# Linear attention in the second layer: reordered stages on TensorE, ScalarE and VectorE, with the pair copies split in two

A Trainium2 kernel in raw Bass, reviewed for correctness before it was run.

## The reference

~~~python
import numpy as np
import jax
import jax.numpy as jnp
def _softmax(x, axis=-1):
    return jax.nn.softmax(x, axis=axis)
def _gelu(x):
    return jax.nn.gelu(x, approximate=True)
def _silu(x):
    return jax.nn.silu(x)
def _sigmoid(x):
    return jax.nn.sigmoid(x)
def _layernorm(x, axis=-1, eps=1e-05):
    m = jnp.mean(x, axis=axis, keepdims=True)
    v = jnp.var(x, axis=axis, keepdims=True)
    return (x - m) / jnp.sqrt(v + eps)
def _scatter_add(tgt, idx, src, axis=0):
    return tgt.at[idx].add(src)
def _segment_sum(src, seg, n):
    return jax.ops.segment_sum(src, seg, n)
kernel_name = 'mk_macaron_d2_jaxref_r4_87f14c'
def setup_inputs(seed: int=0):
    np.random.seed(seed)
    _w = jnp.asarray
    def _L0_attn_setup():
        import jax, jax.numpy as jnp
        import numpy as np
        D_MODEL = 256
        NUM_HEADS = 16
        HEAD_DIM = D_MODEL // NUM_HEADS
        key = jax.random.key(seed)
        k_x, k_qkv, k_o = jax.random.split(key, 3)
        B, L = (2, 512)
        x = jax.random.normal(k_x, (B, L, D_MODEL), dtype=jnp.float32)
        s = 1.0 / np.sqrt(D_MODEL)
        W_qkv = jax.random.uniform(k_qkv, (3 * D_MODEL, D_MODEL), dtype=jnp.float32, minval=-s, maxval=s)
        W_o = jax.random.uniform(k_o, (D_MODEL, D_MODEL), dtype=jnp.float32, minval=-s, maxval=s)
        return {'x': x, 'W_qkv': W_qkv, 'W_o': W_o}
    _L0_attn_in = _L0_attn_setup()
    def _L0_ffn_setup():
        import jax, jax.numpy as jnp
        import numpy as np
        H = 256
        I = 1024
        E = 4
        LN_EPS = 1e-12
        def _layer_norm(x, gamma, beta, eps=LN_EPS):
            mu = jnp.mean(x, axis=-1, keepdims=True)
            var = jnp.mean(jnp.square(x - mu), axis=-1, keepdims=True)
            return (x - mu) * jax.lax.rsqrt(var + eps) * gamma + beta
        key = jax.random.key(seed)
        ks = jax.random.split(key, 8)
        B, S = (4, 128)
        scale = 0.02
        return {'hidden_states': jax.random.normal(ks[0], (B, S, H), jnp.float32), 'W_router': jax.random.normal(ks[1], (H, E), jnp.float32) * scale, 'W1': jax.random.normal(ks[2], (E, H, I), jnp.float32) * scale, 'b1': jax.random.normal(ks[3], (E, I), jnp.float32) * scale, 'Wo': jax.random.normal(ks[4], (I, H), jnp.float32) * scale, 'bo': jax.random.normal(ks[5], (H,), jnp.float32) * scale, 'ln_gamma': jnp.ones((H,), jnp.float32), 'ln_beta': jnp.zeros((H,), jnp.float32)}
    _L0_ffn_in = _L0_ffn_setup()
    def _L1_attn_setup():
        import jax, jax.numpy as jnp
        import numpy as np
        H = 16
        def _kernel(x, gamma, beta):
            mean = x.mean(axis=-1, keepdims=True)
            std = jnp.std(x, axis=-1, ddof=1, keepdims=True)
            xn = (x - mean) / (std + 1e-06)
            return jnp.square(gamma * xn + beta)
        key = jax.random.key(seed)
        ks = jax.random.split(key, 9)
        B, T, C = (2, 512, 256)
        x = jax.random.normal(ks[0], (B, T, C), jnp.float32)
        Wqkv = jax.random.normal(ks[1], (C, 3 * C), jnp.float32) * 0.02
        bqkv = jnp.zeros((3 * C,), jnp.float32)
        gamma_q = jax.random.uniform(ks[2], (C,), jnp.float32)
        beta_q = jax.random.uniform(ks[3], (C,), jnp.float32)
        gamma_k = jax.random.uniform(ks[4], (C,), jnp.float32)
        beta_k = jax.random.uniform(ks[5], (C,), jnp.float32)
        Wo = jax.random.normal(ks[6], (C, C), jnp.float32) * 0.02
        bo = jnp.zeros((C,), jnp.float32)
        return {'x': x, 'Wqkv': Wqkv, 'bqkv': bqkv, 'gamma_q': gamma_q, 'beta_q': beta_q, 'gamma_k': gamma_k, 'beta_k': beta_k, 'Wo': Wo, 'bo': bo}
    _L1_attn_in = _L1_attn_setup()
    def _L1_ffn_setup():
        import jax, jax.numpy as jnp
        import numpy as np
        BLOCK = 16
        _GRID = jnp.array([0.0, 0.5, 1.0, 1.5, 2.0, 3.0, 4.0, 6.0], dtype=jnp.float32)
        _MID = jnp.array([0.25, 0.75, 1.25, 1.75, 2.5, 3.5, 5.0], dtype=jnp.float32)
        def fp4_quant_dequant(x):
            shape = x.shape
            xb = x.reshape(shape[:-1] + (shape[-1] // BLOCK, BLOCK))
            scale = jnp.max(jnp.abs(xb), axis=-1, keepdims=True) / 6.0
            scale = jnp.maximum(scale, jnp.float32(1e-12))
            xn = xb / scale
            idx = jnp.searchsorted(_MID, jnp.abs(xn))
            q = _GRID[idx] * jnp.sign(xn) * scale
            return q.reshape(shape)
        def fp4_linear(x, w):
            xq = fp4_quant_dequant(x)
            wq = fp4_quant_dequant(w)
            return jnp.einsum('bsk,nk->bsn', xq, wq)
        key = jax.random.key(seed)
        k1, k2, k3, k4 = jax.random.split(key, 4)
        H, I = (256, 704)
        x = jax.random.normal(k1, (4, 1024, H), dtype=jnp.float32)
        w_gate = jax.random.normal(k2, (I, H), dtype=jnp.float32) * 0.02
        w_up = jax.random.normal(k3, (I, H), dtype=jnp.float32) * 0.02
        w_down = jax.random.normal(k4, (H, I), dtype=jnp.float32) * 0.02
        return {'x': x, 'w_gate': w_gate, 'w_up': w_up, 'w_down': w_down}
    _L1_ffn_in = _L1_ffn_setup()
    _d = {'L0_attn_x': _L0_attn_in['x'], 'L0_attn_W_qkv': _L0_attn_in['W_qkv'], 'L0_attn_W_o': _L0_attn_in['W_o'], 'L0_ffn_W_router': _L0_ffn_in['W_router'], 'L0_ffn_W1': _L0_ffn_in['W1'], 'L0_ffn_b1': _L0_ffn_in['b1'], 'L0_ffn_Wo': _L0_ffn_in['Wo'], 'L0_ffn_bo': _L0_ffn_in['bo'], 'L0_ffn_ln_gamma': _L0_ffn_in['ln_gamma'], 'L0_ffn_ln_beta': _L0_ffn_in['ln_beta'], 'L1_attn_Wqkv': _L1_attn_in['Wqkv'], 'L1_attn_bqkv': _L1_attn_in['bqkv'], 'L1_attn_gamma_q': _L1_attn_in['gamma_q'], 'L1_attn_beta_q': _L1_attn_in['beta_q'], 'L1_attn_gamma_k': _L1_attn_in['gamma_k'], 'L1_attn_beta_k': _L1_attn_in['beta_k'], 'L1_attn_Wo': _L1_attn_in['Wo'], 'L1_attn_bo': _L1_attn_in['bo'], 'L1_ffn_w_gate': _L1_ffn_in['w_gate'], 'L1_ffn_w_up': _L1_ffn_in['w_up'], 'L1_ffn_w_down': _L1_ffn_in['w_down']}
    _x0 = _d['L0_attn_x']
    _d['L0_attn_x'] = jax.random.normal(jax.random.fold_in(jax.random.key(seed), 1), (4, 1024, 256), dtype=_x0.dtype)
    del _x0
    return _d
def reference(L0_attn_x, L0_attn_W_qkv, L0_attn_W_o, L0_ffn_W_router, L0_ffn_W1, L0_ffn_b1, L0_ffn_Wo, L0_ffn_bo, L0_ffn_ln_gamma, L0_ffn_ln_beta, L1_attn_Wqkv, L1_attn_bqkv, L1_attn_gamma_q, L1_attn_beta_q, L1_attn_gamma_k, L1_attn_beta_k, L1_attn_Wo, L1_attn_bo, L1_ffn_w_gate, L1_ffn_w_up, L1_ffn_w_down):
    def _L0_attn_ref(x, W_qkv, W_o):
        import jax, jax.numpy as jnp
        import numpy as np
        D_MODEL = 256
        NUM_HEADS = 16
        HEAD_DIM = D_MODEL // NUM_HEADS
        B, L, D = x.shape
        H, dk = (NUM_HEADS, HEAD_DIM)
        qkv = (x @ W_qkv.T).reshape(B, L, 3, H, dk)
        q = qkv[:, :, 0].transpose(0, 2, 1, 3)
        k = qkv[:, :, 1].transpose(0, 2, 1, 3)
        v = qkv[:, :, 2].transpose(0, 2, 1, 3)
        scale = 1.0 / np.sqrt(dk).astype(np.float32)
        attn = jnp.einsum('bhqd,bhkd->bhqk', q, k) * scale
        causal = jnp.tril(jnp.ones((L, L), dtype=bool))
        attn = jnp.where(causal, attn, -jnp.inf)
        attn = jax.nn.softmax(attn, axis=-1)
        y = jnp.einsum('bhqk,bhkd->bhqd', attn, v)
        y = y.transpose(0, 2, 1, 3).reshape(B, L, D)
        return y @ W_o.T
    def _L0_ffn_ref(hidden_states, W_router, W1, b1, Wo, bo, ln_gamma, ln_beta):
        import jax, jax.numpy as jnp
        import numpy as np
        H = 256
        I = 1024
        E = 4
        LN_EPS = 1e-12
        def _layer_norm(x, gamma, beta, eps=LN_EPS):
            mu = jnp.mean(x, axis=-1, keepdims=True)
            var = jnp.mean(jnp.square(x - mu), axis=-1, keepdims=True)
            return (x - mu) * jax.lax.rsqrt(var + eps) * gamma + beta
        B, S, _ = hidden_states.shape
        x = hidden_states.reshape(-1, H)
        logits = x @ W_router
        expert_idx = jnp.argmax(logits, axis=-1)
        h = jnp.einsum('th,ehi->tei', x, W1) + b1
        h = jax.nn.gelu(h, approximate=False)
        onehot = jax.nn.one_hot(expert_idx, E, dtype=x.dtype)
        intermediate = jnp.einsum('te,tei->ti', onehot, h)
        y = intermediate @ Wo + bo + x
        y = _layer_norm(y, ln_gamma, ln_beta)
        return y.reshape(B, S, H)
    def _L1_attn_ref(x, Wqkv, bqkv, gamma_q, beta_q, gamma_k, beta_k, Wo, bo):
        import jax, jax.numpy as jnp
        import numpy as np
        H = 16
        def _kernel(x, gamma, beta):
            mean = x.mean(axis=-1, keepdims=True)
            std = jnp.std(x, axis=-1, ddof=1, keepdims=True)
            xn = (x - mean) / (std + 1e-06)
            return jnp.square(gamma * xn + beta)
        B, T, C = x.shape
        D = C // H
        qkv = x @ Wqkv + bqkv
        q, k, v = jnp.split(qkv, 3, axis=2)
        kerq = _kernel(q, gamma_q, beta_q)
        kerk = _kernel(k, gamma_k, beta_k)
        kerq = kerq.reshape(B, T, H, D).transpose(0, 2, 1, 3)
        kerk = kerk.reshape(B, T, H, D).transpose(0, 2, 1, 3)
        vh = v.reshape(B, T, H, D).transpose(0, 2, 1, 3)
        kv = jnp.cumsum(jnp.einsum('bhtf,bhtg->bhtfg', kerk, vh), axis=2)
        out = jnp.einsum('bhtf,bhtfg->bhtg', kerq, kv)
        Z = 1.0 / (jnp.einsum('bhtf,bhtf->bht', kerq, jnp.cumsum(kerk, axis=2)) + 1e-06)
        out = out * Z[..., None]
        out = out.transpose(0, 2, 1, 3).reshape(B, T, C)
        return out @ Wo + bo
    def _L1_ffn_ref(x, w_gate, w_up, w_down):
        import jax, jax.numpy as jnp
        import numpy as np
        BLOCK = 16
        _GRID = jnp.array([0.0, 0.5, 1.0, 1.5, 2.0, 3.0, 4.0, 6.0], dtype=jnp.float32)
        _MID = jnp.array([0.25, 0.75, 1.25, 1.75, 2.5, 3.5, 5.0], dtype=jnp.float32)
        def fp4_quant_dequant(x):
            shape = x.shape
            xb = x.reshape(shape[:-1] + (shape[-1] // BLOCK, BLOCK))
            scale = jnp.max(jnp.abs(xb), axis=-1, keepdims=True) / 6.0
            scale = jnp.maximum(scale, jnp.float32(1e-12))
            xn = xb / scale
            idx = jnp.searchsorted(_MID, jnp.abs(xn))
            q = _GRID[idx] * jnp.sign(xn) * scale
            return q.reshape(shape)
        def fp4_linear(x, w):
            xq = fp4_quant_dequant(x)
            wq = fp4_quant_dequant(w)
            return jnp.einsum('bsk,nk->bsn', xq, wq)
        gate = fp4_linear(x, w_gate)
        y = fp4_linear(x, w_up)
        h = jax.nn.silu(gate) * y
        return fp4_linear(h, w_down)
    x = L0_attn_x
    x = x + 0.5 * _L0_ffn_ref(_layernorm(x, axis=-1), L0_ffn_W_router, L0_ffn_W1, L0_ffn_b1, L0_ffn_Wo, L0_ffn_bo, L0_ffn_ln_gamma, L0_ffn_ln_beta)
    x = x + _L0_attn_ref(_layernorm(x, axis=-1), L0_attn_W_qkv, L0_attn_W_o)
    x = x + 0.5 * _L0_ffn_ref(_layernorm(x, axis=-1), L0_ffn_W_router, L0_ffn_W1, L0_ffn_b1, L0_ffn_Wo, L0_ffn_bo, L0_ffn_ln_gamma, L0_ffn_ln_beta)
    x = x + 0.5 * _L1_ffn_ref(_layernorm(x, axis=-1), L1_ffn_w_gate, L1_ffn_w_up, L1_ffn_w_down)
    x = x + _L1_attn_ref(_layernorm(x, axis=-1), L1_attn_Wqkv, L1_attn_bqkv, L1_attn_gamma_q, L1_attn_beta_q, L1_attn_gamma_k, L1_attn_beta_k, L1_attn_Wo, L1_attn_bo)
    x = x + 0.5 * _L1_ffn_ref(_layernorm(x, axis=-1), L1_ffn_w_gate, L1_ffn_w_up, L1_ffn_w_down)
    return x
_drawn_inputs = setup_inputs
def setup_inputs(seed=0):
    import zlib
    import numpy as np
    out = dict(_drawn_inputs(seed))
    spreads = {'L0_ffn_ln_gamma': (1.0, 0.2),
     'L0_ffn_ln_beta': (0.0, 0.1),
     'L1_attn_bqkv': (0.0, 0.505),
     'L1_attn_bo': (0.0, 0.1)}
    factors = {'L0_ffn_b1': 8.0,
     'L0_ffn_bo': 4.505,
     'L1_attn_Wqkv': 8.0,
     'L1_attn_gamma_q': 8.0,
     'L1_attn_beta_q': 8.0,
     'L1_attn_gamma_k': 8.0,
     'L1_attn_beta_k': 8.0,
     'L1_attn_Wo': 3.249,
     'L1_ffn_w_gate': 3.93,
     'L1_ffn_w_up': 3.756,
     'L1_ffn_w_down': 3.721}
    for name, (base, spread) in spreads.items():
        noise = np.random.default_rng([zlib.crc32(name.encode()), seed]).standard_normal(out[name].shape)
        drawn = base * np.exp(spread * noise) if base else spread * noise
        out[name] = jnp.asarray(drawn.astype(out[name].dtype))
    for name, factor in factors.items():
        out[name] = (out[name] * factor).astype(out[name].dtype)
    return out
~~~

## The kernel before

This version passed the check below.

Parts that the change does not touch are left out, as marked.

~~~python
from contextlib import ExitStack
import concourse.bass as bass
from concourse import mybir
F32 = mybir.dt.float32
BF16 = mybir.dt.bfloat16
I32 = mybir.dt.int32
U32 = mybir.dt.uint32
ALU = mybir.AluOpType
ACT = mybir.ActivationFunctionType
AX = mybir.AxisListType
P = 128
BATCH, SEQ, D = 4, 1024, 256
TOKENS = BATCH * SEQ
TILES = TOKENS // P
BT = SEQ // P
KD = D // P
HEADS, HD = 16, 16
HG = 4
GROUPS = HEADS // HG
ITS = BATCH * GROUPS
EXPERTS, INNER = 4, 1024
KI = INNER // P
SLOTS = TILES + EXPERTS - 1
FI = 704
KF = -(-FI // P)
BLOCK = 16
LN_EPS = 1e-5
MOE_EPS = 1e-12
NEG = -1e30
QROWS, KROWS = (0, 0, 1, 1, 0, 2), (0, 1, 0, 1, 2, 0)
SROWS = HD * len(QROWS)
REGION = P + TOKENS
FIRST_TILES = 12
FIRST_SLOTS = FIRST_TILES - EXPERTS + 1
STEPS = 4
LEAD = FIRST_TILES + 16
HOP = 3
# ... lines 38 to 105 left out
WEIGHT_LOADS = 3
# ... lines 107 to 173 left out
def route(nc, st, sem, tag, ctx, psT, psY, psA, psL, psFirst, area=None):
# ... lines 175 to 180 left out
    MOMENTS, CHOICE, HIT, PLACED = 3, 7, 2, 4
    COUNTED, ADDED_UP, POSITIONED, LISTED, NUMBERED = 1, 2, 3, 4, 5
    COUNTS1, FILLED, MARKED1 = 1, 9, 11
    COUNTS2, BEGUN, MARKED2, SPREAD = 2, 14, 16, 19
    G = 4
    AHEAD = 3
    NG = TILES // G
    GE = G * EXPERTS
    FQ = FIRST_TILES * EXPERTS
    sb = lambda n, s, d=F32: ctx.enter_context(nc.sbuf_tensor(tag + n, s, d))
# ... lines 191 to 195 left out
    J = 5 if after_attention else 0
# ... lines 197 to 214 left out
    XN = st.V
# ... lines 216 to 234 left out
    def vector(dve):
# ... lines 236 to 239 left out
        def join(t, p):
            dve.wait_ge(projected, t + 1)
            dve.tensor_tensor(st.X[:, t, :], psA[:, 0:D], st.X[:, t, :], ALU.add).then_inc(joined, 1)
        def measure(t, p):
            g = t // G
            c, i = moment_chain.at(g), g % AHEAD
# ... lines 246 to 304 left out
    def scalar(act):
        def norm(t, p):
            i = t // G % AHEAD
            act.wait_ge(shifted, t // G + 1)
            act.activation(XN[:, t, :], st.X[:, t, :], ACT.Identity,
                           bias=shift[i][:, p:p + 1], scale=rstd[i][:, p:p + 1]).then_inc(normed, 1)
        def evacuate(t, p):
            act.wait_ge(turned, t + 1)
            reuse(act, logit, t)
            act.activation(xnT[p % 2].rearrange("p k q -> p (k q)"), psT[:, 0:D],
                           ACT.Copy).then_inc(evacuated, 1)
        def evacuate_y(t, p):
            act.wait_ge(yturned, t + 1)
            reuse(act, projected, t)
# ... lines 319 to 335 left out
    def tensor(pe):
        def turn_y(t, p):
            reuse(pe, yevac, t, back=1)
            for k in range(KD):
                mm = pe.transpose(psY[:, k * P:(k + 1) * P], st.V[:, t, k * P:(k + 1) * P], st.ident[:])
            mm.then_inc(yturned, 1)
        def project(t, p):
# ... lines 343 to 347 left out
            mm.then_inc(projected, 1)
        def turn(t, p):
            pe.wait_ge(normed, t + 1)
            reuse(pe, evacuated, t, back=1)
# ... lines 352 to 383 left out
        if not after_attention:
            pe.wait_ge(st.router_loaded, 16)
        return [(1, project), (0, turn_y)] * after_attention + [(J + 7, turn), (J + 8, router), (J + 13, count_up, G)]
    def first_order_tensor(pe):
        def count(t, p):
# ... lines 389 to 532 left out
    FIRST_AT, LAST_AT, WEIGHTS_AT = J + FIRST_TILES + 9, J + TILES + 9, J + 12
# ... lines 534 to 545 left out
def experts(nc, st, sem, tag, ctx, r, psT, psH, psY, fp4=None, ring=TILES):
# ... lines 547 to 552 left out
    OUT, SCALE, UP, ROWED = 5, 2, 2, 25
    GATHERED = 4
    landed = [sem(tag + f"landed{i}") for i in (0, 1)]
    sb = lambda n, s, d=F32: ctx.enter_context(nc.sbuf_tensor(tag + n, s, d))
# ... lines 557 to 598 left out
    def tensor(pe):
        def turn(t, p):
            pe.wait_ge(x_in[p], 8 * (t - p) + 16)
            reuse(pe, evacuated, t, back=1)
            if fp4:
# ... lines 604 to 606 left out
                if piece_of(t) is not None:
                    fp4.turn(pe, piece_of(t), psT)
            for k in range(KD):
                mm = pe.transpose(psT[:, k * P:(k + 1) * P], xs[p][:, k * P:(k + 1) * P], st.ident[:])
# ... lines 611 to 623 left out
        def down_proj(t, p, half):
# ... lines 625 to 633 left out
            if half == UP - 1:
                mm.then_inc(down, 1)
        return [(0, turn), (1, lambda t, p: up_proj(t, p, 0)), (1.25, lambda t, p: up_proj(t, p, 1)),
                (2.5, lambda t, p: down_proj(t, p, 0)), (2.75, lambda t, p: down_proj(t, p, 1))]
    def scalar(act):
        def evacuate(t, p):
            act.wait_ge(turned, t + 1)
            reuse(act, up, t, UP)
# ... lines 642 to 645 left out
        def activate(t, p):
            act.wait_ge(set_bias, t + 1)
            reuse(act, down, t)
            for half in range(UP):
# ... lines 650 to 653 left out
                ins.then_inc(gelu, 1)
        return [(0, evacuate), (1.5, activate)]
    def vector(dve):
        chain = Chain(dve, out, OUT, st.pause[:])
# ... lines 658 to 665 left out
        def finish(t, p):
# ... lines 667 to 674 left out
            c.end()
        def norm(t, p):
            dve.wait_ge(rooted, t + 1)
            normalize(dve, y[p][:], y[p][:], moments[p][:], rstd[p][:]).then_inc(normed, 1)
# ... lines 679 to 722 left out
        return ([(0, quantize_weights)] * (fp4 is not None) + [(0, take_bias), (r.done_at + 1, place_results), (3, finish),
                (3.75, norm)] + [(3.75, set_spare_rows)] * (fp4 is None))
    def gpsimd(pool):
        chain = Chain(pool, scaled, SCALE)
# ... lines 727 to 768 left out
def queries_keys_values(nc, st, sem, tag, ctx, psT, psQ, psV, arrived, joined, measured_at, free):
    names = "moment rooted normed turned evacuated qk high rest cut v v_out".split()
    moment, rooted, normed, turned, evacuated, qk, high, rest, cut, v_ready, v_out = (sem(tag + n) for n in names)
    G = 4
    NG = TILES // G
    CH = 2 * D // P
    FIRST_BATCH = BT // G
    assert NG - FIRST_BATCH == len(QROWS)
    stored = [sem(tag + f"stored{c}") for c in range(CH)]
    MOMENTS = 3
    sb = lambda n, s, d=F32: ctx.enter_context(nc.sbuf_tensor(tag + n, s, d))
# ... lines 780 to 788 left out
    def normalize_vector(dve):
        chain = Chain(dve, moment, MOMENTS, st.pause[:])
        def measure(t, p):
            g, i = t // G, t // G % 2
            c = chain.at(g)
# ... lines 794 to 809 left out
            c.end()
        def norm(t, p):
            g, i = t // G, t // G % 2
            dve.wait_ge(rooted, g + 1)
            for j in range(G):
                normalize(dve, st.V[:, t + j, :], st.X[:, t + j, :], moments[i][:, j, :],
                          rstd[i][:, j:j + 1]).then_inc(normed, 1)
        return [(measured_at, measure, G), (lambda t: measured_at(t) + 1, norm, G)]
    def normalize_gpsimd(pool):
        def root(t, p):
# ... lines 820 to 864 left out
    def tensor(pe):
        def turn(g, p):
            if g == 0:
                pe.wait_ge(*free[0])
# ... lines 869 to 876 left out
        def project(g, p):
# ... lines 878 to 880 left out
            for c in range(CH):
# ... lines 882 to 894 left out
                mm.then_inc(v_ready, 1)
        return [(0, turn), (1, project)]
    def scalar(act):
        def evacuate(g, p):
            reuse(act, v_ready, g, G)
            for j in range(G):
# ... lines 901 to 904 left out
        def take(g, p):
            for c in range(CH):
# ... lines 907 to 911 left out
                act.activation(st.V[:, g * G + c, :], psV[c % 2][:, 0:D], ACT.Copy).then_inc(v_out, 1)
        return [(0, evacuate), (1, take)]
    def end(sp):
        for s in stored:
# ... lines 916 to 918 left out
def first_layer_phase(nc, st, sem):
    RING = 8
    with ExitStack() as ctx:
        ps = lambda n: ctx.enter_context(nc.psum_tensor("b_" + n, [P, 512], F32))
        T, H0, H1, Y, RT, RY, RA, RL = (ps(n) for n in "T H0 H1 Y RT RY RA RL".split())
        st.gathered = ctx.enter_context(nc.sbuf_tensor("b_gathered", [P, RING, D], F32))
# ... lines 925 to 951 left out
def attention_phase(nc, st, sem, tag):
# ... lines 953 to 956 left out
    KROW = SROWS + 2
    MAX = 4
    RING = 3
    LEAD = 9
    LAG = 3
    HALF = BT // 2
# ... lines 963 to 974 left out
    S, E = len(s_pieces), len(e_pieces)
# ... lines 976 to 979 left out
    def order(it):
# ... lines 981 to 986 left out
        for j in range(E if it < ITS else 8):
# ... lines 988 to 994 left out
            for kt in range(BT):
                due = last_e[kt] + LAG
                if due < E and j == due and it < ITS:
                    yield "weigh", it, kt
                elif due >= E and j == due - E and it > 0:
                    yield "weigh", it - 1, kt
            if j == last_e[HALF - 1] + LAG + 2 and it < ITS:
                yield "out", it, 0
            if j == last_e[BT - 1] + LAG - E + 2 and it > 0:
                yield "out", it - 1, 1
            if j == last_e[HALF - 1] + LAG + 5 and it < ITS:
                yield "turn", it, 0
            if j == last_e[BT - 1] + LAG - E + 5 and it > 0:
                yield "turn", it - 1, 1
    def whole():
        for it in range(-1, ITS + 1):
            yield from order(it)
    s_place = {w: n for n, w in enumerate(w for w in whole() if w[0] in ("s", "max", "turn"))}
    o_place = {w: n for n, w in enumerate(w for w in whole() if w[0] == "out")}
    with ExitStack() as ctx:
        sb = lambda n, s, d=F32: ctx.enter_context(nc.sbuf_tensor(tag + n, s, d))
        ps = lambda n, s, d=F32: ctx.enter_context(nc.psum_tensor(tag + n, s, d))
# ... lines 1017 to 1022 left out
        PT = [sb(f"PT{i}", [P, HG, SEQ]) for i in (0, 1)]
# ... lines 1024 to 1078 left out
        def _(pe):
# ... lines 1080 to 1100 left out
            def score_e(it, j):
# ... lines 1102 to 1116 left out
                mm.then_inc(e_filled, 1)
            def weigh(it, kt):
                pe.wait_ge(e_drained, it * E + last_e[kt] + 1)
                pe.wait_ge(cleared, it * BT + kt + 1)
# ... lines 1121 to 1136 left out
            def turn_out(it, c):
                out = free_s(s_place["turn", it, c])
                pe.wait_ge(o_out, o_place["out", it, c] + 1)
                for i in range(HALF):
# ... lines 1141 to 1143 left out
            for kind, it, which in whole():
                if kind == "s":
                    score_s(it, which)
                elif kind == "e":
                    score_e(it, which)
                elif kind == "weigh":
                    weigh(it, which)
                elif kind == "max":
                    turn_max(it)
                elif kind == "turn":
                    turn_out(it, which)
        @block.vector
        def _(dve):
# ... lines 1157 to 1177 left out
            def take_max(it):
# ... lines 1179 to 1182 left out
                dve.tensor_copy(maxT[it % 2][:], psS[place % RING][0:2 * HG * BT, 0:P // 2].bitcast(BF16)
                                ).then_inc(s_drained, 1)
            def divide(it, c):
                place = s_place["turn", it, c]
                dve.wait_ge(s_filled, place + 1)
                o = psS[place % RING][:].rearrange("p (t h w) -> p t h w", t=HALF, w=32)
# ... lines 1189 to 1193 left out
            for kind, it, which in whole():
# ... lines 1195 to 1198 left out
                elif kind == "max":
                    take_max(it)
                elif kind == "turn":
                    divide(it, which)
        @block.scalar
        def _(act):
# ... lines 1205 to 1216 left out
            def take_out(it, c):
                act.wait_ge(weighted, BT * it + HALF * (c + 1))
                if it > 0:
                    act.wait_ge(s_filled, s_place["turn", it - 1, c] + 1)
                act.activation(ou[:, c * 512:(c + 1) * 512], psO[:, c * 512:(c + 1) * 512],
                               ACT.Copy).then_inc(o_out, 1)
# ... lines 1223 to 1247 left out
class Fp4Weights:
    STEPS = 9
    def __init__(self, nc, st, ctx):
        self.st, self.loaded = st, st.fp4_loaded
        sb = lambda n, s, d=F32: ctx.enter_context(nc.sbuf_tensor("fw_" + n, s, d))
# ... lines 1253 to 1262 left out
    def allocate(self, nc, sem, ctx):
        sb = lambda n, s, d=F32: ctx.enter_context(nc.sbuf_tensor("fw_" + n, s, d))
# ... lines 1265 to 1277 left out
    def quantize(self, dve, n):
# ... lines 1279 to 1287 left out
        c.end()
    def turn(self, pe, n, ps):
        pe.wait_ge(self.quant, self.STEPS * (n + 1))
        src = self.source(n)
# ... lines 1292 to 1304 left out
class FeedForwardBuffers:
    def __init__(self, nc, st, ctx):
        sb = lambda n, s, d=F32: ctx.enter_context(nc.sbuf_tensor("ff_" + n, s, d))
        XB, HB = D // BLOCK, FI // BLOCK
# ... lines 1309 to 1327 left out
def feed_forward(st, sem, tag, work, psT, psGate, psUp, psH, psY, ready, free, joined=None, result=None):
# ... lines 1329 to 1333 left out
    DIVIDED = 4
    XB, HB = D // BLOCK, FI // BLOCK
    written = sem(tag + "written")
    OUT_TILES = 4
# ... lines 1338 to 1346 left out
    def vector(dve):
# ... lines 1348 to 1350 left out
        def pad(t, p):
            if "pad" in free:
                dve.wait_ge(*free["pad"])
            for i in (0, 1):
                dve.memset(hq[i][:, FI:], 0.0).then_inc(padded, 1)
        def measure(t, p):
            c, i = moment_chain.at(t), p // 2
            reuse(dve, normed, t, back=4)
# ... lines 1359 to 1361 left out
            if joined:
                pair = st.X[:, bass.ds(t, 2), :]
                dve.tensor_tensor(pair, pair, st.gathered[:, bass.ds(t, 2), :], ALU.add).then_inc(joined, 2)
                dve.wait_ge(joined, t + 2)
            take_moments_of_pair(dve, c, st.X, t, stats[i], moments[i], LN_EPS)
# ... lines 1367 to 1393 left out
        def add(t, p):
            dve.wait_ge(down, t + 1)
            dve.scalar_tensor_tensor(out=st.X[:, t, :], in0=psY[:, 0:D], scalar=0.5, in1=st.X[:, t, :],
                                     op0=ALU.mult, op1=ALU.add).then_inc(added, 1)
        return [(8, multiply), (8, divide_h), (10, add), (0, measure, 2), (3, divide_x, 2), (4, round_x, 2), (8, round_h)]
    def gpsimd(pool):
        x_chain = Chain(pool, xdone, XD, tiles=2)
# ... lines 1401 to 1428 left out
    def scalar(act):
        def norm(t, p):
            i = p // 2
            act.wait_ge(shifted, t + 2)
# ... lines 1433 to 1439 left out
        def size_h(t, p):
            act.wait_ge(hquant, HQ * t + DIVIDED)
            act.activation(hm[p % 2][:], hv[p % 2], ACT.Abs, scale=2.0 ** 22).then_inc(hmag, 1)
        def evacuate(t, p):
            act.wait_ge(turned, t + 1)
            reuse(act, upped, t)
# ... lines 1446 to 1450 left out
        def evacuate_h(t, p):
            act.wait_ge(hturned, t + 1)
            reuse(act, down, t)
            act.activation(hqT[p % 2].rearrange("p k q -> p (k q)"), psH[:, 0:KF * P], ACT.Copy).then_inc(hevac, 1)
        return [(8, size_h), (6, evacuate), (3, size_x, 2), (7, gate), (9, evacuate_h), (2, norm, 2)]
    def tensor(pe):
        def first(t, stage):
            if isinstance(t, int) and t == 0 and stage in free:
                pe.wait_ge(*free[stage])
        def turn(t, p):
            first(t, "turn")
            pe.wait_ge(xdone, XD * (t - p % 2 + 2))
            reuse(pe, evacuated, t, back=1)
# ... lines 1464 to 1490 left out
        def down_proj(t, p):
# ... lines 1492 to 1496 left out
            mm.then_inc(down, 1)
        return [(6, turn), (7, gate_proj), (9, turn_h), (7, up_proj), (9, down_proj)]
    ends = Store()
    ends.evacuated, ends.silu, ends.divided, ends.hevac, ends.added = ((evacuated, TILES), (silu, TILES),
        (hquant, HQ * (TILES - 1) + DIVIDED), (hevac, TILES), (added, TILES))
    return Part(TILES, 4, True, tensor=tensor, scalar=scalar, vector=vector, gpsimd=gpsimd), write_result, ends
LINEAR_LOADS = 17
def load_linear(sp, st):
# ... lines 1505 to 1513 left out
    for e in (0, 1):
        for rg in range(4):
            at = e * 64 + rg * HD
            sp.dma_start(st.lin_wo[at:at + HD, :, :], rows[rg * 32 + e * HD:rg * 32 + (e + 1) * HD, :, :]
                         ).then_inc(st.lin_loaded, 16)
    sp.wait_ge(st.lin_loaded, 16 * LINEAR_LOADS)
def linear_attention(nc, st, sem, tag, ctx, w1, gT, psA, psT, psQ, psO, psS, ready, free, joined):
    names = ("moment rooted normed turned evacuated qk_made v_made biased rooted2 scaled affine squared_k kturned "
             "kevac pairs copied cleared weighed updated stated o_out o_turned divided yturned yevac out added "
             "shifted set_v set_s halves").split()
    (moment, rooted, normed, turned, evacuated, qk_made, v_made, biased, rooted2, scaled, affine, squared_k, kturned,
     kevac, pairs, copied, cleared, weighed, updated, stated, o_out, o_turned, divided, yturned, yevac, out, added,
     shifted, set_v, set_s, halves) = (sem(tag + n) for n in names)
    MOMENTS, BIAS, SCALED, AFFINE, KEVAC, DIVIDED, STATED = 3, 7, 4, 2, 6, 3, 2
    QK_BIASED, V_BIASED = 1, 2
    ROWG = 4
    W = 32
    def states_before(t):
        return sum(1 for u in range(t) if (u + 1) % BT)
    sb = lambda n, s, d=F32: ctx.enter_context(nc.sbuf_tensor(tag + n, s, d))
# ... lines 1534 to 1544 left out
    V = st.V[:].rearrange("p t d -> p (t d)")
    at = pair_of(V, 0, ROWG, 512)
    vv = pair_of(V, 4096, HEADS, W) + pair_of(V, 5120, HEADS, W)
    qk, qn = pair_of(V, 6144, 2, D), pair_of(V, 7168, 2, D)
# ... lines 1549 to 1559 left out
    SW = 2 * (HD + 1)
    def head(c, rg, e):
        return c * (HEADS // KD) + 2 * rg + e
    def gpsimd(pool):
        def prepare(t, p):
            if t > 0:
                return
# ... lines 1567 to 1597 left out
        def select(t, p):
            for rg in range(ROWG):
                pool.wait_ge(copied, ROWG * t + rg + 1)
                a = at[p % 2][:, rg, :].rearrange("p (a q) -> p a q", a=4)
                pool.affine_select(out=a, in_=a, compare_op=ALU.is_ge, fill=0.0, base=0,
                                   pattern=[[0, 4], [1, P]], channel_multiplier=-1).then_inc(cleared, 1)
        return [(0, prepare), (7, select), (6, affine_k), (3, shift), (1, root, 2), (5, root_qk)]
    def vector(dve):
        moment_chain = Chain(dve, moment, MOMENTS, st.pause[:], tiles=2)
        bias_chain, scale_chain = Chain(dve, biased, BIAS), Chain(dve, scaled, SCALED)
        divide_chain = Chain(dve, divided, DIVIDED)
        def prepare(t, p):
            if t > 0:
                return
# ... lines 1612 to 1619 left out
            for table, column in ((gamma_half, st.lin_gamma_col), (beta_half, st.lin_beta_col)):
                h.done(dve.tensor_tensor(table[:], column[:, 0, :].unsqueeze(2).broadcast_to([P, KD, 2]), wide, ALU.mult))
        def measure(t, p):
            c, i = moment_chain.at(t), p // 2
            dve.wait_ge(ready, t + 2)
            reuse(dve, rooted, t, back=4)
            take_moments_of_pair(dve, c, st.X, t, stats[i], moments[i], LN_EPS)
            c.end()
        def norm(t, p):
            i = p // 2
            dve.wait_ge(rooted, t + 2)
            reuse(dve, turned, t, back=3)
            for j in (0, 1):
                normalize(dve, xn[i][:, j, :], st.X[:, t + j if j else t, :], moments[i][:, j, :],
                          rstd[i][:, j:j + 1]).then_inc(normed, 1)
        def scale_qk(t, p):
            c = scale_chain.at(t)
            dve.wait_ge(rooted2, t + 1)
# ... lines 1638 to 1644 left out
            c.end()
        def bias_qkv(t, p):
            c = bias_chain.at(t)
            dve.wait_ge(qk_made, t + 1)
# ... lines 1649 to 1653 left out
            dve.wait_ge(v_made, t + 1)
            reuse(dve, updated, t, back=4)
            c.link(dve.tensor_tensor(vv[p][:, :, 0:HD], psV[:, 0:D].rearrange("p (h d) -> p h d", d=HD),
                                     st.lin_bias[:, 2 * D:].rearrange("p (h d) -> p h d", d=HD), ALU.add))
            dve.memset(st.pause[:], 0.0)
            for a in (0, 1):
                ins = dve.bn_stats(stats2[p % 2][:, a, :], qk[p % 2][:, a, :])
                (c.link if a else c.done)(ins)
            dve.memset(st.pause[:], 0.0)
            for a in (0, 1):
                ins = dve.bn_aggr(moments2[p % 2][:, a, :], stats2[p % 2][:, a, :])
                (c.link if a else c.done)(ins)
            c.done(dve.tensor_scalar(moments2[p % 2][:, :, 1], moments2[p % 2][:, :, 1], D / (D - 1.0), None, ALU.mult))
            c.end()
        def take_state(t, p):
            if (t + 1) % BT == 0:
                return
            done = STATED * states_before(t)
            if t == 0:
                dve.wait_ge(set_s, 2)
            dve.wait_ge(updated, t + 1)
            dve.wait_ge(stated, done)
            sums = psS[:, 0:KD * SW].rearrange("p (c e w) -> p c e w", c=KD, e=2)
            dve.tensor_scalar(even_part[:], sums[:, :, 0, :], half[:, 0:1], None, ALU.mult).then_inc(stated, 1)
            dve.wait_ge(stated, done + 1)
            dve.scalar_tensor_tensor(out=state[(t + 1) % 2][:, :, 0:HD + 1], in0=sums[:, :, 1, :], scalar=half[:, 1:2],
                                     in1=even_part[:], op0=ALU.mult, op1=ALU.add).then_inc(stated, 1)
        def divide(t, p):
            c = divide_chain.at(t)
            dve.wait_ge(o_turned, t + 1)
            reuse(dve, yturned, t)
            reuse(dve, divided, t, DIVIDED)
            o = psR.rearrange("p (h w) -> p h w", w=W)
            c.link(dve.tensor_scalar(denom[p % 2][:], o[:, :, HD], 1e-6, None, ALU.add))
            c.link(dve.reciprocal(denom[p % 2][:], denom[p % 2][:]))
            c.done(dve.tensor_tensor(y[p % 2].rearrange("p (h d) -> p h d", d=HD), o[:, :, 0:HD],
                                     denom[p % 2][:].unsqueeze(2).broadcast_to([P, HEADS, HD]), ALU.mult))
            c.end()
        def add(t, p):
            dve.wait_ge(out, t + 1)
            dve.wait_ge(shifted, t + 1)
            dve.tensor_tensor(st.X[:, t, :], psZ[:, 0:D], st.X[:, t, :], ALU.add).then_inc(added, 1)
        return [(8, take_state), (6, scale_qk), (0, measure, 2), (2, norm, 2), (1, prepare), (5, bias_qkv), (9, add), (8, divide)]
    def scalar(act):
        def evacuate(t, p):
            act.wait_ge(turned, t + 1)
            reuse(act, v_made, t)
            act.activation(xnT[p % 2].rearrange("p k q -> p (k q)"), psX[:, 0:D], ACT.Copy).then_inc(evacuated, 1)
        def square(t, p):
            if t == 0:
                act.wait_ge(halves, 6)
            act.wait_ge(kturned, t + 1)
            reuse(act, weighed, t)
            for c in range(KD):
                for e in (0, 1):
                    act.activation(halfq[p % 2][:, c, e, :], psT[:, c * P:(c + 1) * P], ACT.Square,
                                   bias=beta_half[:, c, e:e + 1], scale=gamma_half[:, c, e:e + 1]).then_inc(kevac, 1)
            for c in range(KD):
                act.activation(kerT[p % 2][:, c, :], psT[:, D + c * P:D + (c + 1) * P], ACT.Square,
                               bias=st.lin_beta_col[:, 1, c:c + 1], scale=st.lin_gamma_col[:, 1, c:c + 1]
                               ).then_inc(kevac, 1)
        def square_k(t, p):
            act.wait_ge(affine, AFFINE * (t + 1))
            reuse(act, updated, t)
            act.activation(ker[p % 2], kg[p % 2], ACT.Square).then_inc(squared_k, 1)
        def copy_pairs(t, p):
            act.wait_ge(pairs, t + 1)
            reuse(act, weighed, t)
            for rg in range(ROWG):
                act.activation(at[p % 2][:, rg, :], psA[rg], ACT.Copy).then_inc(copied, 1)
        def evacuate_o(t, p):
            act.wait_ge(weighed, t + 1)
            reuse(act, o_turned, t)
            act.activation(oT[p % 2], psO, ACT.Copy).then_inc(o_out, 1)
        def evacuate_y(t, p):
            act.wait_ge(yturned, t + 1)
            reuse(act, out, t)
            act.activation(yT[p % 2].rearrange("p k q -> p (k q)"), psT[:, 0:D], ACT.Copy).then_inc(yevac, 1)
        return [(8, evacuate_o), (9, evacuate_y), (7, copy_pairs), (4, evacuate), (6, square), (6, square_k)]
    def tensor(pe):
        def first(t, stage):
            if t == 0:
                pe.wait_ge(*free[stage])
        def pair(t, p):
            first(t, "pair")
            pe.wait_ge(kevac, KEVAC * (t + 1))
            pe.wait_ge(evacuated, min(t + 3, TILES))
            pe.wait_ge(biased, BIAS * min(t + 1, TILES - 1) + V_BIASED)
            if t >= 2:
                pe.wait_ge(divided, DIVIDED * (t - 1))
            if t >= 3:
                pe.wait_ge(added, t - 2)
            for c in range(KD):
                for rg in range(ROWG):
                    rows = slice(32 * rg, 32 * rg + 32)
                    mm = pe.matmul(psA[rg][:, c * 2 * P:(c + 1) * 2 * P], kerT[p % 2][rows, c, :],
                                   halfq[p % 2][rows, c, :, :].rearrange("p e q -> p (e q)"), start=c == 0, stop=True,
                                   skip_group_check=True)
            mm.then_inc(pairs, 1)
        def project_qk(t, p):
            if t == 0:
                pe.wait_ge(st.lin_loaded, 16 * LINEAR_LOADS)
            first(t, "project_qk")
            pe.wait_ge(evacuated, t + 1)
            if t >= 1:
                pe.wait_ge(biased, BIAS * (t - 1) + QK_BIASED)
            for k in range(KD):
                mm = pe.matmul(psQ, xnT[p % 2][:, k, :], st.lin_w[:, k, 0:2 * D], start=k == 0, stop=k == KD - 1)
            mm.then_inc(qk_made, 1)
        def turn(t, p):
            first(t, "turn")
            pe.wait_ge(normed, t + 1)
            if t >= 1:
                pe.wait_ge(evacuated, t)
            if t >= 3:
                pe.wait_ge(copied, ROWG * (t - 3) + 1)
            for k in range(KD):
                mm = pe.transpose(psX[:, k * P:(k + 1) * P], xn[p // 2][:, p % 2, k * P:(k + 1) * P], st.ident[:])
            mm.then_inc(turned, 1)
        def project_v(t, p):
            if t >= 1:
                pe.wait_ge(biased, BIAS * (t - 1) + V_BIASED)
            if t >= 2:
                pe.wait_ge(copied, ROWG * (t - 2) + 2)
            for k in range(KD):
                mm = pe.matmul(psV[:, 0:D], xnT[p % 2][:, k, :], st.lin_w[:, k, 2 * D:], start=k == 0,
                               stop=k == KD - 1)
            mm.then_inc(v_made, 1)
        def out_proj(t, p):
            pe.wait_ge(yevac, t + 1)
            if t >= 1:
                pe.wait_ge(added, t)
            if t + 2 < TILES:
                pe.wait_ge(copied, ROWG * (t + 2) + 4)
            else:
                pe.wait_ge(copied, ROWG * TILES)
            for k in range(KD):
                mm = pe.matmul(psZ[:, 0:D], yT[p % 2][:, k, :], st.lin_wo[:, k, :], start=k == 0, stop=k == KD - 1)
            mm.then_inc(out, 1)
        def turn_o(t, p):
            pe.wait_ge(o_out, t + 1)
            pe.wait_ge(copied, ROWG * min(t + 1, TILES - 1) + 3)
            if t >= 1:
                pe.wait_ge(divided, DIVIDED * t)
            for a in range(4):
                mm = pe.transpose(psR[:, a * P:(a + 1) * P], oT[p % 2][:, a * P:(a + 1) * P], st.ident[:])
            mm.then_inc(o_turned, 1)
        def turn_qk(t, p):
            pe.wait_ge(scaled, SCALED * (t + 1))
            if t >= 1:
# ... lines 1804 to 1810 left out
            mm.then_inc(kturned, 1)
        def weigh(t, p):
            begins = t % BT == 0
            first(t, "weigh")
            if t >= 1:
                pe.wait_ge(o_out, t)
            if not begins:
                pe.wait_ge(stated, STATED * states_before(t))
                for c in range(KD):
                    for rg in range(ROWG):
                        rows = slice(32 * rg, 32 * rg + 32)
                        pe.matmul(psO[rows, c * 2 * P:(c + 1) * 2 * P], state[t % 2][rows, c, :],
                                  halfq[p % 2][rows, c, :, :].rearrange("p e q -> p (e q)"), start=c == 0,
                                  stop=False, skip_group_check=True)
            pe.wait_ge(cleared, ROWG * (t + 1))
            for c in range(KD):
                for e in (0, 1):
                    for rg in range(ROWG):
                        a = 2 * c + e
                        mm = pe.matmul(psO[32 * rg:32 * rg + 32, a * P:(a + 1) * P], vv[p][:, head(c, rg, e), :],
                                       at[p % 2][:, rg, a * P:(a + 1) * P], start=begins and a == 0,
                                       stop=True, skip_group_check=True)
            mm.then_inc(weighed, 1)
        def update(t, p):
            first(t, "update")
            pe.wait_ge(squared_k, t + 1)
            if t >= 1:
                pe.wait_ge(stated, STATED * states_before(t))
            for c in range(KD):
                for rg in range(ROWG):
                    h0 = head(c, rg, 0)
                    mm = pe.matmul(psS[32 * rg:32 * rg + 32, c * SW:(c + 1) * SW],
                                   ker[p % 2][:, c * P + 32 * rg:c * P + 32 * rg + 32],
                                   vv[p][:, h0:h0 + 2, 0:HD + 1], start=t % BT == 0 and c == 0, stop=True,
                                   skip_group_check=True)
            mm.then_inc(updated, 1)
        def turn_y(t, p):
            pe.wait_ge(divided, DIVIDED * (t + 1))
            pe.wait_ge(kevac, KEVAC * min(t + 3, TILES))
            if t >= 1:
                pe.wait_ge(yevac, t)
            for k in range(KD):
                mm = pe.transpose(psT[:, k * P:(k + 1) * P], y[p % 2][:, k * P:(k + 1) * P], st.ident[:])
            mm.then_inc(yturned, 1)
        return [(7, pair), (5, project_qk), (4, turn), (5, project_v), (9, out_proj), (8, turn_o), (6, turn_qk), (7, weigh),
                (7, update), (8, turn_y)]
    ends = Store()
    ends.stated, ends.copied, ends.yevac, ends.added, ends.o_out = ((stated, STATED * states_before(TILES)),
        (copied, ROWG * TILES), (yevac, TILES), (added, TILES), (o_out, TILES))
    return Part(TILES, 4, False, tensor=tensor, scalar=scalar, vector=vector, gpsimd=gpsimd), ends
def second_layer_phase(nc, st, sem, result):
    FF, LIN, LAST = SLOTS - 4.75, SLOTS + 29.75, SLOTS + 62.25
    st.lin_loaded = sem("lin_loaded")
    with ExitStack() as ctx:
        ps = lambda n, w: ctx.enter_context(nc.psum_tensor("s_" + n, [P, w], F32))
        T, HH, R0, R1, Y = ps("T", 512), ps("HH", 1024), ps("R0", 1024), ps("R1", 1024), ps("Y", 512)
        half = lambda bank, i: bank[:, i * 512:(i + 1) * 512]
        work = FeedForwardBuffers(nc, st, ctx)
        r = route(nc, st, sem, "r1_", ctx, half(R0, 0), half(R0, 1), half(R1, 0), half(R1, 1), Y, work.sil)
        e, gather, ends = experts(nc, st, sem, "e1_", ctx, r, T, [half(HH, 0), half(HH, 1)], Y, fp4=st.fp4)
        free = {"turn": ends.evacuated, "up": ends.gelu, "down": ends.finished, "pad": (st.fp4.turned, len(st.fp4.pieces))}
        f, _, fends = feed_forward(st, sem, "f0_", work, T, R0, HH, R1, Y, ends.arrived, free, joined=ends.joined)
        free = {"turn": fends.silu, "project_qk": fends.divided, "pair": fends.hevac, "weigh": fends.added,
                "update": fends.evacuated}
        l, lends = linear_attention(nc, st, sem, "l_", ctx, ends.w1, ends.gT, [half(R0, 0), half(R0, 1), half(R1, 0), half(R1, 1)],
                                    half(HH, 1), half(HH, 0), Y[:], T[:], fends.added[0], free, (ends.joined, TILES))
        free = {"turn": lends.stated, "gate": lends.copied, "up": lends.yevac, "turn_h": lends.added, "down": lends.o_out}
        g, write_result, _ = feed_forward(st, sem, "f1_", work, T, R0, HH, R1, Y, lends.added[0], free, result=result)
        of = lambda part, engine, start, eng: (start, 1, part.n, part.unroll, part.loop, part.engines[engine](eng))
        rest = lambda engine, eng: (of(f, engine, FF, eng), of(l, engine, LIN, eng), of(g, engine, LAST, eng))
        block = ctx.enter_context(nc.Block())
        @block.sync
        def _(sp):
            r.sync(sp)
            interleave(sp, of(e, "sync", 0, sp))
            load_linear(sp, st)
            write_result(sp)
        @block.tensor
        def _(pe):
            interleave(pe, of(e, "tensor", 0, pe), *r.tensor(pe), *rest("tensor", pe))
        @block.scalar
        def _(act):
            interleave(act, of(e, "scalar", 0, act), *r.scalar(act), *rest("scalar", act))
        @block.vector
        def _(dve):
            interleave(dve, of(e, "vector", 0, dve), *r.vector(dve), *rest("vector", dve))
        @block.gpsimd
        def _(pool):
            interleave(pool, of(e, "gpsimd", 0, pool), *r.gpsimd(pool), (0, 1, TILES, 4, False, gather(pool)),
                       *rest("gpsimd", pool))
def build(nc, ins, out):
# ... lines 1902 to 1923 left out
    def run(phase, *args):
        own = []
        def sem(name):
            own.append(nc.alloc_semaphore(name))
# ... lines 1928 to 1931 left out
    st.sorted_x = nc.dram_tensor("sorted_x", [EXPERTS * REGION, D], F32, kind="Internal").ap()
    st.sorted_y = nc.dram_tensor("sorted_y", [SLOTS * P, D], F32, kind="Internal").ap()
    st.qk_parts = nc.dram_tensor("qk_parts", [3, 2, ITS, HG * HD, SEQ], BF16, kind="Internal").ap()
    with ExitStack() as ctx:
        def sb(name, shape, dt=F32):
            return ctx.enter_context(nc.sbuf_tensor(name, shape, dt))
# ... lines 1938 to 1964 left out
        st.router_loaded = nc.alloc_semaphore("router_loaded")
        st.weights_loaded = nc.alloc_semaphore("weights_loaded")
        st.b1_loaded, st.zeros_stored, st.rows_loaded, st.wo_loaded = (
            nc.alloc_semaphore(n) for n in ("b1_loaded", "zeros_stored", "rows_loaded", "wo_loaded"))
        st.fp4_loaded = nc.alloc_semaphore("fp4_loaded")
        st.x_loaded = [nc.alloc_semaphore(f"x_loaded{q}") for q in range(8)]
# ... lines 1971 to 1979 left out
        st.stacked = [nc.alloc_semaphore(f"stacked{i}") for i in range(3)]
        st.V = sb("V", [P, TILES, D])
        with ExitStack() as stacks:
            st.sq, st.sk = ([stacks.enter_context(nc.sbuf_tensor(n + "0", [P, HG, SEQ], BF16))] for n in ("sq", "sk"))
# ... lines 1984 to 1999 left out
def kernel(**inputs):
# ... lines 2001 to 2032 left out
    ins = {k: nc.dram_tensor(k, v.shape, _mybir.dt.from_np(v.dtype), kind="ExternalInput").ap()
           for k, v in arrays.items()}
    out = nc.dram_tensor("out", (TOKENS, D), _mybir.dt.float32, kind="ExternalOutput").ap()
# ... lines 2036 to 2039 left out
~~~

## The change

The change reorders one pipeline step of `linear_attention` so that engines wait less on each other. The transposes of `y` move to the start of the following step. The pair copies are split so that the evacuation of `y` runs between their halves, and `turn_o`/`divide` come before `out_proj`/`add`. The semaphores, buffers and PSUM banks stay as they are.

~~~diff
--- before.py
+++ after.py
@@ -1692,9 +1692,9 @@
         def add(t, p):
             dve.wait_ge(out, t + 1)
             dve.wait_ge(shifted, t + 1)
             dve.tensor_tensor(st.X[:, t, :], psZ[:, 0:D], st.X[:, t, :], ALU.add).then_inc(added, 1)
-        return [(8, take_state), (6, scale_qk), (0, measure, 2), (2, norm, 2), (1, prepare), (5, bias_qkv), (9, add), (8, divide)]
+        return [(8, take_state), (6, scale_qk), (0, measure, 2), (2, norm, 2), (1, prepare), (5, bias_qkv), (8, divide), (9, add)]
     def scalar(act):
         def evacuate(t, p):
             act.wait_ge(turned, t + 1)
             reuse(act, v_made, t)
@@ -1715,12 +1715,13 @@
         def square_k(t, p):
             act.wait_ge(affine, AFFINE * (t + 1))
             reuse(act, updated, t)
             act.activation(ker[p % 2], kg[p % 2], ACT.Square).then_inc(squared_k, 1)
-        def copy_pairs(t, p):
-            act.wait_ge(pairs, t + 1)
-            reuse(act, weighed, t)
-            for rg in range(ROWG):
+        def copy_pairs(t, p, rgs):
+            if rgs[0] == 0:
+                act.wait_ge(pairs, t + 1)
+                reuse(act, weighed, t)
+            for rg in rgs:
                 act.activation(at[p % 2][:, rg, :], psA[rg], ACT.Copy).then_inc(copied, 1)
         def evacuate_o(t, p):
             act.wait_ge(weighed, t + 1)
             reuse(act, o_turned, t)
@@ -1728,9 +1729,10 @@
         def evacuate_y(t, p):
             act.wait_ge(yturned, t + 1)
             reuse(act, out, t)
             act.activation(yT[p % 2].rearrange("p k q -> p (k q)"), psT[:, 0:D], ACT.Copy).then_inc(yevac, 1)
-        return [(8, evacuate_o), (9, evacuate_y), (7, copy_pairs), (4, evacuate), (6, square), (6, square_k)]
+        return [(8, evacuate_o), (7, lambda t, p: copy_pairs(t, p, (0, 1))), (9, evacuate_y),
+                (7, lambda t, p: copy_pairs(t, p, (2, 3))), (4, evacuate), (6, square), (6, square_k)]
     def tensor(pe):
         def first(t, stage):
             if t == 0:
                 pe.wait_ge(*free[stage])
@@ -1851,10 +1853,10 @@
                 pe.wait_ge(yevac, t)
             for k in range(KD):
                 mm = pe.transpose(psT[:, k * P:(k + 1) * P], y[p % 2][:, k * P:(k + 1) * P], st.ident[:])
             mm.then_inc(yturned, 1)
-        return [(7, pair), (5, project_qk), (4, turn), (5, project_v), (9, out_proj), (8, turn_o), (6, turn_qk), (7, weigh),
-                (7, update), (8, turn_y)]
+        return [(7, pair), (9, turn_y), (5, project_qk), (4, turn), (5, project_v), (6, turn_qk), (8, turn_o), (9, out_proj),
+                (7, weigh), (7, update)]
     ends = Store()
     ends.stated, ends.copied, ends.yevac, ends.added, ends.o_out = ((stated, STATED * states_before(TILES)),
         (copied, ROWG * TILES), (yevac, TILES), (added, TILES), (o_out, TILES))
     return Part(TILES, 4, False, tensor=tensor, scalar=scalar, vector=vector, gpsimd=gpsimd), ends
~~~

## The check

The check is the build for the chip, then a run in the instruction-level simulator with its race detector on. The run must end, and the outputs must be finite and agree with the reference within bounds. The ways it can end:

A. it passes
B. a data race: two accesses to the same memory (SBUF, PSUM or DRAM) that nothing orders, a PSUM bank conflict among them
C. a semaphore race: a wait that different increments can meet, or an increment or clear that is not ordered with a wait and can change what the wait sees
D. deadlock or hang: instructions wait on each other for ever, whether the build finds the cycle, the simulator stops, or the run times out
E. NaN or inf turns up in an output or on the way
F. wrong values: finite, but they differ from the reference by more than the check allows
G. a read of memory that was never written or still holds another tile's data, or an access out of bounds
H. the build refuses the kernel: no space, an operand or instruction that the hardware rules do not allow, or a check of the builder such as low-precision accumulation
I. the chip stops the program with an error

## The review, before the run

**Assumption.** `interleave` is not shown. The fractional starts and stages (`LIN = SLOTS + 29.75`, `(1.25, ...)`) indicate that each engine's program is sorted by start + tile + stage, with list order breaking ties.

**Steady state.** In the step where stage 9 handles tile t, TensorE runs `pair(t+2)`, `turn_y(t)`, `project_qk(t+4)`, `turn(t+5)`, `project_v(t+4)`, `turn_qk(t+3)`, `turn_o(t+1)`, `out_proj(t)`, `weigh(t+2)`, `update(t+2)`.

- `psT`: the users still alternate `turn_qk(t+2)`, `turn_y(t)`, `turn_qk(t+3)`, as before. `pe.wait_ge(kevac, KEVAC * min(t + 3, TILES))` covers the squares of t+2. The partly hidden waits of `turn_qk` must already have covered `evacuate_y(t)`, so they still fit.
- `psA` and its apparent aliases `psX`, `psV`, `psR`, `psZ`: `pair(t+2)` waits for `evacuate(t+4)`, the V bias of t+3, `divide(t)` and `add(t-1)`. These are the last readers of the previous step. The overwriters wait for `copied` at +1, +2, +3 and +4, in the order in which the split copies still increment it.
- Split `copy_pairs`: the second half has no wait, but it follows the first half of the same tile on the in-order ScalarE. `copied` still rises by four per tile, in rg order.
- ScalarE cycle check: `evacuate_y(t)` needs `turn_y(t)`, the second TensorE item. `copy_pairs(2,3)` follows it and releases `turn_o` and `out_proj`. There is no cycle.
- `y[p % 2]`: `divide(t+1)` waits for `turn_y(t-1)` through `reuse(dve, yturned, t)`, which is one step earlier. Safe.
- VectorE: `divide` then `add` matches TensorE's new `turn_o` then `out_proj`.
- `psO`, `psS`, state: the order of `weigh`, `update`, `evacuate_o` and `take_state` and their waits are unchanged.
- No shape, dtype or arithmetic changes, and no buffer is read that was not written before.

**Handover into the second feed-forward: the least trustworthy place.** `LAST = SLOTS + 62.25` is untouched, but the last `turn_y` has moved a whole step. TILES is 32. Times below are relative to SLOTS.

- Last `turn_y(31)` before the change: 29.75 + 31 + 8 = 68.75.
- Last `turn_y(31)` after the change: 29.75 + 31 + 9 = 69.75.
- `up_proj(0)` of the second feed-forward: 62.25 + 7 = 69.25.

`up_proj` writes `HH`. One half of `HH` is linear attention's `psT`, so the call passes `"up": lends.yevac`, that is `(yevac, TILES)`. The helper `first` evidently issues that wait at tile 0: `pe.wait_ge(*free[stage])`.

Before the change, TensorE had issued `turn_y(31)` at 68.75. It could then stop at 69.25 until ScalarE finished `evacuate_y(31)` at 69.75. ScalarE's earlier work at 69.25 waits on TensorE only for `turn(1)` and `gate_proj(0)`, and both precede `up_proj(0)` there. The margin was half a step.

After the change, TensorE reaches `up_proj(0)` with `yevac` at 31 and waits for 32. The missing increment comes from `evacuate_y(31)`, which waits at `act.wait_ge(yturned, t + 1)` for `yturned` to reach 32. That increment comes from `turn_y(31)`, which now stands behind `up_proj(0)` in the same in-order TensorE stream. The cycle is closed.

The other handover waits hold. `stated` needs `update(30)` at 66.75, before the turn at 68.25. `copied` needs `pair(31)` at 67.75, before the gate at 69.25. `added` needs `out_proj(31)` at 69.75, before `turn_h` at 71.25. The entry from the first feed-forward is not affected, since no stage that waits there has moved.

The escape would be an `interleave` that groups by whole steps and places linear attention first. The quarter-step offsets argue against that.

A 0.10, B 0.03, C 0.01, D 0.83, E 0.005, F 0.01, G 0.005, H 0.01, I 0.00

Forecast: D

## The result

The version deadlocked.

~~~text
DeadlockException: Deadlock detected!
simulate(): machine quiescent with 23 timeline(s) still parked — deadlock:
  core 0 I-17680: parked on SemWait { wait: SyncWait { sync_type: semaphore, id: 241, ant_name: Some("f1_added"), wait_mode: sem_ge_imm, wait_value: Some(4), wait_reg: None }, receive_overhead_ns: 0 }
  core 0 I-22786: parked on DeviceAcquire { device: Engine { engine: PE, component: WAIT_STAGE }, role: OTHER, parts: DeviceParts { mask: 65535, mode: 0 } }
  core 0 I-22786: parked on SemWait { wait: SyncWait { sync_type: semaphore, id: 217, ant_name: Some("l_yevac"), wait_mode: sem_ge_imm, wait_value: Some(32), wait_reg: None }, receive_overhead_ns: 29 }
  core 0 I-22787: parked on DeviceAcquire { device: Engine { engine: PE, component: WAIT_STAGE }, role: OTHER, parts: DeviceParts { mask: 65535, mode: 0 } }
  core 0 I-22788: parked on DeviceAcquire { device: Engine { engine: PE, component: WAIT_STAGE }, role: OTHER, parts: DeviceParts { mask: 65535, mode: 0 } }
  core 0 I-22789: parked on DeviceAcquire { device: Engine { engine: PE, component: WAIT_STAGE }, role: OTHER, parts: DeviceParts { mask: 65535, mode: 0 } }
  core 0 I-22792: parked on DeviceAcquire { device: Engine { engine: PE, component: WAIT_STAGE }, role: OTHER, parts: DeviceParts { mask: 65535, mode: 0 } }
  core 0 I-25294: parked on SemWait { wait: SyncWait { sync_type: semaphore, id: 216, ant_name: Some("l_yturned"), wait_mode: sem_ge_imm, wait_value: Some(32), wait_reg: None }, receive_overhead_ns: 4 }
  core 0 I-29957: parked on SemWait { wait: SyncWait { sync_type: semaphore, id: 218, ant_name: Some("l_out"), wait_mode: sem_ge_imm, wait_value: Some(32), wait_reg: None }, receive_overhead_ns: 11 }
  core 0 I-32114: parked on SemWait { wait: SyncWait { sync_type: semaphore, id: 236, ant_name: Some("f1_hquant"), wait_mode: sem_ge_imm, wait_value: Some(6), wait_reg: None }, receive_overhead_ns: 35 }
  core 0 I-32116: parked on DeviceAcquire { device: Engine { engine: Pool, component: WAIT_STAGE }, role: OTHER, parts: DeviceParts { mask: 65535, mode: 0 } }
  core 0 I-32118: parked on DeviceAcquire { device: Engine { engine: Pool, component: WAIT_STAGE }, role: OTHER, parts: DeviceParts { mask: 65535, mode: 0 } }
  Core 0: PE waits for ACT, ACT waits for PE.
  The program has branches, so an instruction said to be still to come may never run.
  Core 0: PE is stuck at I-22786 (Matmult, kernel.py:1470): l_yevac (Sem217) is 31 and must be >= 32. ACT I-25295 (Activation, kernel.py:1732) would add 1, but comes 1 instruction after I-25294, where ACT is stuck.
[cut]
~~~

## The repair

A later version passed the same check. Against the failing version:

~~~diff
--- before.py
+++ after.py
@@ -1855,19 +1855,19 @@
                 mm = pe.transpose(psT[:, k * P:(k + 1) * P], y[p % 2][:, k * P:(k + 1) * P], st.ident[:])
             mm.then_inc(yturned, 1)
         return [(7, pair), (9, turn_y), (5, project_qk), (4, turn), (5, project_v), (6, turn_qk), (8, turn_o), (9, out_proj),
                 (7, weigh), (7, update)]
     ends = Store()
     ends.stated, ends.copied, ends.yevac, ends.added, ends.o_out = ((stated, STATED * states_before(TILES)),
         (copied, ROWG * TILES), (yevac, TILES), (added, TILES), (o_out, TILES))
     return Part(TILES, 4, False, tensor=tensor, scalar=scalar, vector=vector, gpsimd=gpsimd), ends
 def second_layer_phase(nc, st, sem, result):
-    FF, LIN, LAST = SLOTS - 4.75, SLOTS + 29.75, SLOTS + 62.25
+    FF, LIN, LAST = SLOTS - 4.75, SLOTS + 29.75, SLOTS + 63
     st.lin_loaded = sem("lin_loaded")
     with ExitStack() as ctx:
         ps = lambda n, w: ctx.enter_context(nc.psum_tensor("s_" + n, [P, w], F32))
         T, HH, R0, R1, Y = ps("T", 512), ps("HH", 1024), ps("R0", 1024), ps("R1", 1024), ps("Y", 512)
         half = lambda bank, i: bank[:, i * 512:(i + 1) * 512]
         work = FeedForwardBuffers(nc, st, ctx)
         r = route(nc, st, sem, "r1_", ctx, half(R0, 0), half(R0, 1), half(R1, 0), half(R1, 1), Y, work.sil)
         e, gather, ends = experts(nc, st, sem, "e1_", ctx, r, T, [half(HH, 0), half(HH, 1)], Y, fp4=st.fp4)
         free = {"turn": ends.evacuated, "up": ends.gelu, "down": ends.finished, "pad": (st.fp4.turned, len(st.fp4.pieces))}
~~~

## Why

**The fault.** TensorE's list in `linear_attention` changed `(8, turn_y)` to `(9, turn_y)`. The start of the next part, `LAST = SLOTS + 62.25`, stayed where it was. The last `turn_y` of linear attention therefore fell behind the first `up_proj` of the second feed-forward, and `up_proj` waits for a result of that `turn_y`.

**The arithmetic.** `TILES` is 4 × 1024 / 128 = 32, so the last trip is t = 31. The body of `interleave` is not printed. The places below assume that each stage sits at start + trip + offset. All are relative to `SLOTS`.

- TensorE `turn_y(31)` in the passing version: 29.75 + 31 + 8 = 68.75.
- TensorE `turn_y(31)` in the failing version: 29.75 + 31 + 9 = 69.75.
- TensorE `up_proj(0)` of the second feed-forward: 62.25 + 7 = 69.25.
- ScalarE `evacuate_y(31)` in both versions: 29.75 + 31 + 9 = 69.75.

**Code order, then the waits.** In the failing TensorE stream `up_proj(0)` comes first and `turn_y(31)` second.

- `up_proj(0)` carries the handover wait `"up": lends.yevac`, which `ends` defines as `(yevac, TILES)`, so 32.
- The 32nd increment of `yevac` comes from ScalarE's `evacuate_y(31)`, whose first line is `act.wait_ge(yturned, t + 1)`, again 32.
- The 32nd increment of `yturned` comes from `turn_y(31)`, which stands behind the stopped `up_proj(0)`.

Each engine then waits for the other, and the tool reports "PE waits for ACT, ACT waits for PE."

**The message fits.** TensorE is stuck at a Matmult at kernel.py:1470 with `l_yevac` at 31. That line lies in `feed_forward`, and of the waits handed to that part only the key `"up"` names `yevac`. ScalarE is parked on `l_yturned` >= 32, one instruction before the activation at line 1732 that would add the missing count.

The wait on `l_out` >= 32 matches VectorE's `add(31)`. Its producer `out_proj(31)`, at 69.75, is also behind `up_proj(0)` on TensorE. The waits on `f1_hquant` and `f1_added` belong to the second feed-forward and are read here as consequences.

**The repair.** Its one changed line sets `LAST` to `SLOTS + 63`. `up_proj(0)` moves to 63 + 7 = 70, after `turn_y(31)` at 69.75. TensorE now issues the transposes before it waits for what they lead to. ScalarE can bring `yevac` to 32, and the wait is met.

This cures the fault. The `yevac` wait stays and still keeps `up_proj` from overwriting `HH` while linear attention's `psT`, which is `half(HH, 1)`, is being read.

**What has nothing to do with it.** The repair keeps the split `copy_pairs`, the swap of `divide` and `add`, and the new places of `turn_qk`, `turn_o` and `out_proj`. The repaired version passes with all of them. Of the edits, it is the offset of `turn_y`, taken together with the old `LAST`, that made the cycle; the repair keeps `(9, turn_y)` as well.

**Not settled.** By the sum, any `LAST` above `SLOTS + 62.75` puts `up_proj(0)` after 69.75. Such a smaller shift is not run. Going back to offset 8 is not run either, and there `turn_y` would also have to return behind `turn_o` in the list, since it waits for `divide` of the same tile, which waits for `turn_o`. Nothing printed shows why 63 was taken or what it costs in time.

## On a chip

The fault would hang the chip too, although no chip run is shown. The Trainium skill's "TensorE: Matmul & The Clock Gate" page says that matmuls stay in program order, that a transpose is a matmul, and that only weight loads are pulled ahead, so `turn_y(31)` could not pass the waiting `up_proj(0)`. The skill's "Debugging Trainium Hangs" page names unsatisfiable semaphore waits as a cause of hangs, ended by the execution timeout.

## The review in hindsight

The review was right in letter and in cause. The deciding step was to leave the steady state, which it found safe, and place the last trip against the next part: "Last `turn_y(31)` after the change: 29.75 + 31 + 9 = 69.75" against "`up_proj(0)` of the second feed-forward: 62.25 + 7 = 69.25".

It then followed `yevac` at 32 back through `evacuate_y(31)` and `yturned` to a producer behind the waiter. The tool names the same two engines, with `l_yevac` at 31 and ScalarE parked on `l_yturned` >= 32.

It also showed why the version before passed: TensorE had already issued `turn_y(31)` at 68.75 and could wait at 69.25. That explains how an untouched constant became wrong.

Its main assumption, the ordering rule of `interleave`, was stated as such, and the message and the repair are consistent with it. Its clearance of the reordered lists and the split copies is borne out by the repaired version, which keeps them all and passes. No real flaw is found.

## What to carry to other kernels

When a stage's offset in a software pipeline changes, recompute the place of its last trip against the first trip of every part that follows on the same engine. A steady state without cycles says nothing about this handover. For each wait at a handover, follow the count back to its last producer through every engine. If that chain comes to an instruction that stands later in the waiter's own in-order stream, the program deadlocks; starting the next part later or keeping the stage earlier can cure it.
